# A change to a kernel

A Trainium2 kernel in Tile. Each change is traced through the code before it is run; then its result is given, and at the end why.

## The kernel

This version passes the check below. Parts that the changes do not touch are left out, as marked.

~~~python
from contextlib import ExitStack
import numpy as np
import concourse.bass as bass
import concourse.tile as tile
from concourse import mybir
from concourse.masks import make_identity
from concourse._compat import with_exitstack
F32 = mybir.dt.float32
I32 = mybir.dt.int32
U32 = mybir.dt.uint32
AF = mybir.ActivationFunctionType
ALU = mybir.AluOpType
PSUM = bass.MemoryType.PSUM
DRAM = bass.MemoryType.DRAM
P = 128
H = 128
W = 128
HW = H * W
R = 4
N = R * W
NBLK = H // R
KK = 9
NST = 16
NDIR = 4
DTR = 4
HALF = P // 2
Q = 32
NG = 4
# ... lines 29 to 34 left out
ROWS = 16
BPS = ROWS // R
SB = 8
BPB = SB // R
# ... lines 39 to 49 left out
def row_span(y0, shift, top, rows=R):
    lo, hi = max(0, -(y0 + shift)), min(rows, H - (y0 + shift))
    if lo >= hi:
        return None
    return slice(lo, hi), slice(y0 + lo + shift - top, y0 + hi + shift - top)
def keep_order(tc, started):
    last = {}
    for ins in tc.nc.cur_bb.bb.instructions[started:]:
        before = last.get(ins.engine)
        if before is not None:
            tc.add_manual_dep(
                ins,
                before,
# ... lines 63 to 66 left out
def staged(n, steps):
    for t in range(n + max(lag for lag, _ in steps)):
        for lag, what in steps:
            if 0 <= t - lag < n:
                what(t - lag)
                yield (t + 1) / (n + max(lag for lag, _ in steps))
@with_exitstack
def conv_preact_kernel(ctx: ExitStack, tc: tile.TileContext, a: dict, nb: int):
    nc = tc.nc
    x_in, out = a["x"], a["out"]
    const = ctx.enter_context(tc.tile_pool(name="const", bufs=1))
    small = ctx.enter_context(tc.tile_pool(name="small", bufs=2))
    dram = ctx.enter_context(tc.tile_pool(name="dram", bufs=2, space=DRAM))
    hp = ctx.enter_context(tc.tile_pool(name="sch", bufs=4))
    bp = ctx.enter_context(tc.tile_pool(name="scb", bufs=2))
    sp = ctx.enter_context(tc.tile_pool(name="scp", bufs=2))
    pss = ctx.enter_context(tc.tile_pool(name="scps", bufs=1, space=PSUM))
    psb = ctx.enter_context(tc.tile_pool(name="bgps", bufs=1, space=PSUM))
    def load(pool, src, shape, name, **kw):
        t = pool.tile(shape, F32, name=name, **kw)
        nc.sync.dma_start(t, src)
# ... lines 88 to 93 stand in the diff
    nc.scalar.preload_act_table_set(LOG_EXP)
# ... lines 95 to 100 stand in the diff
    def col(i):
        return vec[:, i : i + 1]
    def eps_col(value, name):
        t = const.tile([P, 1], F32, name=name)
        nc.vector.memset(t, value)
        return t
    gn_eps = eps_col(GN_EPS, "gn_eps")
    pre_eps = eps_col(PRE_EPS, "pre_eps")
    out_eps = eps_col(OUT_EPS, "out_eps")
    minus = eps_col(-1.0, "minus")
    zero = const.tile([P, 2 * P], F32, name="zero")
    nc.vector.memset(zero, 0.0)
    xdt = load(const, a["xdt"], [DTR, NDIR, P], "xdt_sb")
    dtt = load(const, a["dtt"], [DTR, NDIR, P], "dtt_sb")
    wd = const.tile([P, NDIR, P], F32, name="wd")
    for k in range(NDIR):
# ... lines 117 to 119 left out
    neg_a = load(const, a["alog"], [P, NDIR, NST], "neg_a")
    nc.scalar.activation(neg_a, neg_a, AF.Exp)
    nc.vector.tensor_scalar_mul(neg_a, neg_a, -1.0)
    ds = const.tile([P, 1], F32, name="ds")
    nc.vector.reduce_sum(ds, vec[:, V_DS : V_DS + NDIR], axis=mybir.AxisListType.X)
    def blk(t, i):
        return t[:, i * N : (i + 1) * N]
    def rows_of(t, y, n):
        return t[:, y * W : (y + n) * W].rearrange("p (r w) -> p r w", w=W)
    def flat(t):
        return t.rearrange("p r w -> p (r w)")
    def rsqrt(dst, src, eps):
        nc.scalar.activation(dst, src, AF.Ln, bias=eps)
        nc.scalar.activation(dst, dst, AF.Exp, scale=-0.5)
    def gn_affine(stats):
# ... lines 135 to 141 left out
        nc.vector.scalar_tensor_tensor(e, d, d, mv[:, 1:2], ALU.mult, ALU.add)
# ... lines 143 to 147 left out
        nc.vector.scalar_tensor_tensor(sh, pm, -1.0, sc, ALU.mult, ALU.mult)
# ... lines 149 to 151 left out
    def image(name, parts=P):
        return dram.tile([parts, HW], F32, name=name)
    def layer0_table(st):
        xb = x_in[st["b"]].rearrange("c h w -> c (h w)")
        stats = new_stats(st["b"], 0)
        table = dram.tile([TW * TW, 4 * P], F32, name="table")
        tv = table.rearrange("(y x) (q c) -> y x q c", x=TW, q=4)
        xnd = image("xnd")
        with ExitStack() as s:
            lp = s.enter_context(tc.tile_pool(name="l0l", bufs=2))
            got = {}
            def fetch(j):
                got[j] = load(lp, xb[:, 2 * j * N : 2 * (j + 1) * N], [P, 2 * N], "xst", bufs=3)
            def measure(j):
                for i in range(2):
                    nc.vector.bn_stats(stats[:, 2 * j + i, :], blk(got[j], i))
            for f in staged(NBLK // 2, [(0, fetch), (2, measure)]):
                yield 0.25 * f
            sc, sh = gn_affine(stats)
            for y, q in ((0, 0), (H, 2)):
                dst = tv[y, :, q : q + 2, :].rearrange("x q c -> x (q c)")
                nc.sync.dma_start(dst[0:W], zero[0:W])
                nc.sync.dma_start(dst[W : W + 1], zero[0:1])
            for x, q, y in ((0, 0, 1), (W, 1, 1), (0, 2, 0), (W, 3, 0)):
                nc.sync.dma_start(tv[y : y + H, x, q, :], zero[:, 0:P])
            yield 0.25
            def fetch_block(i):
                got["x", i] = load(lp, blk(xb, i), [P, N], "xt", bufs=4)
# ... lines 180 to 186 stand in the diff
                    nc.tensor.transpose(
                        pt[:, r * P : (r + 1) * P], got["n", i][:, r * W : (r + 1) * W], ident
                    )
            def put(i):
                y = i * R
                gt = lp.tile([P, R, P], F32, name="gt")
# ... lines 193 to 203 stand in the diff
        table, xnd = st["table"], st["xn"]
        keep, stats_out = image("x1d"), new_stats(st["b"], 1)
        with ExitStack() as s:
            wp = s.enter_context(tc.tile_pool(name="l0w", bufs=1))
            ow = load(wp, a["ow"], [P, KK, Q], "ow_sb")
            ob = load(wp, a["ob"].partition_broadcast(P), [P, Q], "ob_sb")
            w0 = load(wp, a["w0"], [P, KK, P], "w0_sb")
            xbase = load(wp, a["xbase"], [P, KK], "xbase_sb")
            gp = s.enter_context(tc.tile_pool(name="l0g", bufs=5))
            pp = s.enter_context(tc.tile_pool(name="l0p", bufs=2))
            mp = s.enter_context(tc.tile_pool(name="l0m", bufs=1))
            def floor_weights(pos, tag):
                shape = [P, ROWS * KK]
                whole = mp.tile(shape, I32, name=f"whole{tag}")
                nc.vector.tensor_copy(whole, pos)
                low = mp.tile(shape, F32, name=f"low{tag}")
# ... lines 220 to 234 left out
            def fetch_strip(j):
                y0 = j * ROWS
                top, end = max(0, y0 - 1), min(H, y0 + ROWS + 1)
                xs = pp.tile([P, ROWS + 2, W], F32, name="xs", bufs=1)
                nc.sync.dma_start(xs[:, 0 : end - top, :], rows_of(xnd, top, end - top))
                ybase = pp.tile([P, ROWS, KK], F32, name="ybase")
                nc.sync.dma_start(ybase, a["ybase"][y0 : y0 + ROWS].partition_broadcast(P))
                got["s", j] = xs, ybase, top
            def positions(j):
                y0 = j * ROWS
# ... lines 245 to 248 left out
                for t, ty, tx in taps():
                    for q in range(BPS):
                        rs = row_span(y0 + q * R, ty, top)
                        if rs is not None:
                            (ro, rf), (co, cf) = rs, span(tx, W)
                            jobs[q].append((po3[q * Q : (q + 1) * Q, ro, co], ow[:, t, :], xs[:, rf, cf]))
                for n in range(KK):
                    for q in range(BPS):
                        if n < len(jobs[q]):
                            dst, wt, src = jobs[q][n]
                            nc.tensor.matmul(dst, wt, src, start=n == 0, stop=n == len(jobs[q]) - 1)
# ... lines 260 to 267 left out
                off = mp.tile([P, ROWS, Q], F32, name="off")
                nc.vector.tensor_tensor(
                    off,
                    pt.rearrange("p (n c) -> p n c", c=Q),
                    ob.unsqueeze(1).to_broadcast([P, ROWS, Q]),
# ... lines 273 to 275 left out
                nc.scalar.activation(mask, off[:, :, 18:27], AF.Exp, scale=-1.0)
                yield
                got_axis = []
                for axis in range(2):
                    pos = mp.tile([P, ROWS, KK], F32, name=f"pos{axis}")
                    nc.vector.tensor_scalar(
                        pos, off[:, :, axis:18:2], -MAX_OFF, MAX_OFF, ALU.max, ALU.min
                    )
                    base = ybase if axis == 0 else xbase.unsqueeze(1).to_broadcast([P, ROWS, KK])
                    nc.vector.tensor_tensor(pos, pos, base, ALU.add)
                    got_axis.append((yield from floor_weights(pos.rearrange("p r k -> p (r k)"), axis)))
# ... lines 287 to 294 left out
                nc.vector.scalar_tensor_tensor(hy, hy, float(TW), hx, ALU.mult, ALU.add)
# ... lines 296 to 305 left out
            def gather(n):
                i, k, j, q = where(n)
                if k == 0:
                    got["x", i] = load(pp, blk(xb, i), [P, N], "xres", bufs=3)
                idx = got["i", j][1]
                got["g", n] = g = gp.tile([P, R, 4, P], F32, name="g")
                for r in range(R):
                    m = (r * BPS + q) * KK + k
                    nc.gpsimd.indirect_dma_start(
# ... lines 315 to 317 left out
                        in_offset=bass.IndirectOffsetOnAxis(ap=idx[:, m : m + 1], axis=0),
                    )
            def weigh_low(n):
                i, k, j, q = where(n)
                wv, g = got["i", j][0], got["g", n]
                for r in range(R):
                    for c in range(3):
                        nc.scalar.activation(
                            g[:, r, c, :], g[:, r, c, :], AF.Copy, scale=wv[:, r, q, k, c : c + 1]
                        )
            def weigh(n):
                i, k, j, q = where(n)
                wv, g = got["i", j][0], got.pop(("g", n))
                nc.vector.tensor_tensor(
                    g[:, :, 3, :], g[:, :, 3, :],
                    wv[:, :, q, k, 3:4].to_broadcast([P, R, P]), ALU.mult,
# ... lines 334 to 337 left out
            def turn(n):
                v = got.pop(("v", n))
                got["t", n] = pst = bank(1 + n % 2, "pst")
                for r in range(R):
                    nc.tensor.transpose(pst[:, r * P : (r + 1) * P], v[:, r, :], ident)
            def copy(n):
                got["c", n] = smp = pp.tile([P, N], F32, name="smp")
                nc.scalar.copy(smp, got.pop(("t", n)))
            def project(n):
                i, k, j, q = where(n)
                if k == 0:
                    got["a", i] = bank(0, "acc")
                nc.tensor.matmul(got["a", i], w0[:, k, :], got.pop(("c", n)), start=k == 0, stop=k == KK - 1)
            def add(n):
                i, k, j, q = where(n)
                if k < KK - 1:
                    return
# ... lines 355 to 361 stand in the diff
            yield from ((0.0 for _ in positions(0)))
            steps = [(6, add), (5, copy), (0, gather), (2, weigh_low), (4, turn), (3, weigh), (5, project)]
            for t in range(total + 6):
                f = t / (total + 6)
                if t % per == per - BPS * 2 and t // per + 1 < H // ROWS:
                    fetch_strip(t // per + 1)
                for lag, what in steps:
                    if what is gather and t % per == per - BPS and t // per + 1 < H // ROWS:
                        yield from (f for _ in positions(t // per + 1))
# ... lines 371 to 376 stand in the diff
        x1d, stats = st["x1"], st["stats1"]
        keep, stats_out = image("x2d"), new_stats(st["b"], 2)
        with ExitStack() as s:
            wp = s.enter_context(tc.tile_pool(name="l1w", bufs=1))
            pp = s.enter_context(tc.tile_pool(name="l1p", bufs=2))
            w3 = load(wp, a["w3"], [P, 5, M], "w3_sb")
            w4 = load(wp, a["w4"], [16, M], "w4_sb")
            w5 = load(wp, a["w5"], [16, P], "w5_sb")
            pw = bank(0, "pw")
            nc.tensor.matmul(pw[0:M, 0:P], w4, w5, start=True, stop=True)
            w54 = wp.tile([M, P], F32, name="w54")
            nc.scalar.copy(w54, pw[0:M, 0:P])
            moved = []
            for n in range(2):
                t = wp.tile([M, SB, W], F32, name=f"moved{n}")
                nc.gpsimd.memset(t, 0.0)
                moved.append(t)
            sc, sh = gn_affine(stats)
            got = {}
            def strip(i):
                y0 = i // BPB * SB
                return max(0, y0 - 4), min(H, y0 + SB + 4)
            def fetch(i):
                if i % BPB == 0:
                    top, end = strip(i)
                    got["x", i // BPB] = xr = pp.tile([P, SB + 8, W], F32, name="xr")
                    nc.sync.dma_start(xr[:, 0 : end - top, :], rows_of(x1d, top, end - top))
            def normalise(i):
                j = i // BPB
                top, end = strip(i)
                if i % BPB == 0:
                    got["n", j] = pp.tile([P, SB + 8, W], F32, name="xn1", bufs=3)
                half = (end - top + 1) // 2
                o = slice(0, half) if i % BPB == 0 else slice(half, end - top)
                for y in range(o.start, o.stop, R):
                    sl = slice(y, min(y + R, o.stop))
                    nc.scalar.activation(
                        got["n", j][:, sl, :], got["x", j][:, sl, :], AF.Identity, bias=sh, scale=sc
                    )
            def rows_in(i):
                xn, top = got["n", i // BPB], strip(i)[0]
# ... lines 418 to 420 left out
                for n, (ky, (o, f)) in enumerate(use):
                    nc.tensor.matmul(
                        p1[:, o, :], w3[:, ky, :], xn[:, f, :], start=n == 0, stop=n == len(use) - 1
                    )
            def copy(i):
                j, q = divmod(i, BPB)
                if q == 0:
                    got["t", j] = pp.tile([M, SB, W], F32, name="t")
                nc.scalar.copy(got["t", j][:, q * R : (q + 1) * R, :], got.pop(("p", i)))
            def move(i):
                j, q = divmod(i, BPB)
                if q == BPB - 1:
                    for kx in range(7):
                        o, f = span(3 * kx - 9, W)
                        part = slice(kx * 16, (kx + 1) * 16)
                        nc.sync.dma_start(moved[j % 2][part, :, o], got["t", j][part, :, f])
            def fetch_block(i):
                got["r", i] = load(pp, blk(x1d, i), [P, N], "xr1", bufs=4)
            def columns_in(i):
                j, q = divmod(i, BPB)
                got["q", i] = p2 = bank(1, "p2")
                nc.tensor.matmul(
                    p2, w54, flat(moved[j % 2][:, q * R : (q + 1) * R, :]), start=True, stop=True
                )
            def add(i):
# ... lines 446 to 455 stand in the diff
        x2d, stats = st["x2"], st["stats2"]
        zd, yd = image("zd"), image("yd", HALF)
        urow, ucol = image("urow"), image("ucol")
        low = slice(0, HALF)
        with ExitStack() as s:
            wp = s.enter_context(tc.tile_pool(name="l2w", bufs=1))
            pp = s.enter_context(tc.tile_pool(name="l2p", bufs=2))
            inx = load(wp, a["inx"], [P, P], "inx_sb")
            inz = load(wp, a["inz"], [P, P], "inz_sb")
            convw = load(wp, a["convw"].partition_broadcast(P), [P, KK, P], "convw_sb")
            dww = load(wp, a["dww"], [P, KK], "dww_sb")
            yield 0.0
            diag = wp.tile([P, KK, HALF], F32, name="diag")
            for t in range(KK):
                nc.vector.tensor_mul(convw[:, t, :], convw[:, t, :], inx)
                nc.vector.tensor_scalar_mul(diag[:, t, :], ident[:, 0:HALF], dww[:, t : t + 1])
# ... lines 472 to 481 left out
            def fetch(i):
                if i < NBLK:
                    got["x", i] = load(pp, blk(x2d, i), [P, N], "xr2", bufs=4)
            def centre(i):
                got["d", i] = pd = bank(2, "pd2")
                nc.tensor.matmul(pd, cms, got.pop(("x", i)), start=True, stop=True)
            def square(i):
                pd = got.pop(("d", i))
# ... lines 490 to 496 left out
            def invert(i):
                rsqrt(got["s", i], got.pop(("v", i)), pre_eps)
            def scale(i):
                d = got["d", i]
                nc.gpsimd.tensor_mul(d, d, got.pop(("s", i)))
# ... lines 502 to 505 left out
            def affine(i):
                d = got.pop(("d", i)).rearrange("p (r w) -> p r w", w=W)
                jobs = [(i, slice(1, R + 1), slice(0, R))]
                if i > 0:
                    jobs.append((i - 1, slice(R + 1, R + 2), slice(0, 1)))
                if i + 1 < NBLK:
                    jobs.append((i + 1, slice(0, 1), slice(R - 1, R)))
                for m, to, of in jobs:
                    nc.scalar.activation(
                        window(m)[:, to, :], d[:, of, :], AF.Identity, bias=col(V_PREB), scale=col(V_PREW)
# ... lines 516 to 521 left out
                py3 = py[low].rearrange("p (r w) -> p r w", w=W)
                use = [(t, row_span(i * R, ty, i * R - 1), span(tx, W)) for t, ty, tx in taps()]
                use = [v for v in use if v[1] is not None]
                for n, (t, (ro, rf), (co, cf)) in enumerate(use):
                    first, final = n == 0, n == len(use) - 1
                    nc.tensor.matmul(px3[:, ro, co], convw[:, t, :], win[:, rf, cf], start=first, stop=final)
                    nc.tensor.matmul(py3[:, ro, co], diag[:, t, :], win[:, rf, cf], start=first, stop=final)
                    if n % 2:
                        yield
            def copy(i):
                j, q = divmod(i, BPB)
                if q == 0:
                    got["us", j] = pp.tile([P, SB, W], F32, name="u2")
                    got["zs", j] = pp.tile([P, SB, W], F32, name="z2")
                sl = slice(q * R, (q + 1) * R)
                nc.scalar.activation(
                    flat(got["us", j][:, sl, :]), got.pop(("u", i)), AF.Identity, bias=col(V_CONVB)
# ... lines 539 to 545 stand in the diff
            def finish_strip(i):
                j, q = divmod(i, BPB)
                z = got["zs", j]
                nc.scalar.copy(flat(z[:, q * R : (q + 1) * R, :]), got.pop(("z", i)))
                if q < BPB - 1:
                    return
                u = got.pop(("us", j))
                del got["zs", j]
                y0 = j * SB
                yield
# ... lines 556 to 563 stand in the diff
                o = y0 % CH
# ... lines 565 to 571 stand in the diff
            order = [(0, fetch), (2, centre), (3, spread_variance), pause, pause, (2, square), (3, invert),
                     (4, scale), (7, convolve), (5, affine), pause, (7, copy), (7, gate), pause, pause,
                     (7, finish_strip)]
            for t in range(NBLK + 7):
                f = (t + 1) / (NBLK + 7)
                for step in order:
                    if step is not None:
                        lag, what = step
                        if not 0 <= t - lag < NBLK:
                            continue
                        more = what(t - lag)
# ... lines 583 to 588 stand in the diff
        ys = (image("yrow"), image("ycol"))
        seq = []
        for n, k in enumerate((0, 2, 1, 3)):
            back = k >= 2
            order = reversed(range(NBLK)) if back else range(NBLK)
            seq += [(k, i, back, n % 2 == 1) for i in order]
        carries = {}
        blocks = [{} for _ in seq] + [None]
        def fetch(t):
            if t < len(seq):
                k, i, _, _ = seq[t]
                blocks[t]["u"] = load(sp, blk(us[k % 2], i), [P, N], "u", bufs=3)
        def prepare(t):
            k, i, back, second = seq[t]
            c = blocks[t]
            if k not in carries:
                carries[k] = small.tile([P, NST], F32, name="carry")
                nc.vector.memset(carries[k], 0.0)
            u = c["u"]
            pdt = pss.tile([P, N], F32, name="pdt", tag="misc")
            nc.tensor.matmul(pdt, wd[:, k, :], u, start=True, stop=True)
            yield
# ... lines 611 to 618 stand in the diff
            px = pss.tile([P, N], F32, name="pxbc", tag="misc")
            nc.tensor.matmul(px, xbc[:, k, :], u, start=True, stop=True)
            yield
            one_e = sp.tile([P, N], F32, name="one_e", bufs=1)
            nc.scalar.activation(one_e, e, AF.Identity, bias=1.0)
            yield
            ln = sp.tile([P, N], F32, name="ln", bufs=1)
            nc.scalar.activation(ln, one_e, AF.Ln)
            yield
            nc.scalar.activation(one_e, one_e, AF.Identity, bias=minus)
            yield
            bc = sp.tile([2 * NST, N], F32, name="bc")
# ... lines 631 to 663 stand in the diff
            k, i, back, second = seq[t]
            if g == 0 and half == 0:
                c["y"] = pss.tile([P, N], F32, name="yacc")
            for ng in (2 * half, 2 * half + 1):
                last = g == NG - 1 and ng == NG - 1
                nc.tensor.matmul(
                    c["y"], gather[:, g, :], c["h", g][:, ng, :],
                    start=g == 0 and ng == 0, stop=last and not second,
                )
            if last and second:
                nc.tensor.matmul(c["y"], ident, c["before"], start=False, stop=True)
        def finish(t):
# ... lines 676 to 682 stand in the diff
            h, cb = blocks[t]["h", g], blocks[t]["cb"]
            end = 0 if back else N - 1
            sl = slice(2 * half, 2 * half + 2)
            n = g * NG + 2 * half
            nc.scalar.copy(carries[k][:, n : n + 2].unsqueeze(2), h[:, sl, end : end + 1])
            nc.gpsimd.tensor_mul(h[:, sl, :], h[:, sl, :], cb[:, sl, :])
        for t in range(3):
            fetch(t)
# ... lines 691 to 700 stand in the diff
            c = blocks[t]
            carry = carries[k]
            more = prepare(t + 2) if t + 2 < len(seq) else iter(())
            fetch(t + 3)
            for g in range(NG):
                then = (t, g + 1) if g + 1 < NG else (t + 1, 0)
                soon = (t, g + 2) if g + 2 < NG else (t + 1, g + 2 - NG)
# ... lines 708 to 732 stand in the diff
                        decay(t, g, 3)
                        if before[0] >= 0:
                            sums(*before, 0)
                    if ng == 3:
                        if before[0] >= 0:
                            sums(*before, 1)
                    o, f = h[:, ng, :], c["a", n]
                    if back:
                        o, f = o[:, ::-1], f[:, ::-1]
                    nc.vector.tensor_tensor_scan(o, f, o, carry[:, n : n + 1], ALU.mult, ALU.add)
                    if ng == 3 and then[0] < len(seq):
                        decay(*then, 0)
                    next(more, None)
                    yield (t * NST + n + 1) / slots
            for _ in more:
                pass
        t = len(seq) - 1
        outputs(t, NG - 1, 1)
# ... lines 751 to 756 stand in the diff
        keep, stats_out = image("x3d"), new_stats(st["b"], 3)
        yrow, ycol = st["y"]
        urow = st["u"][0]
        with ExitStack() as s:
            wp = s.enter_context(tc.tile_pool(name="l2tw", bufs=1))
            lp = s.enter_context(tc.tile_pool(name="l2tl", bufs=3))
            pp = s.enter_context(tc.tile_pool(name="l2tp", bufs=2))
            outt = load(wp, a["outt"], [P, P], "outt_sb")
            event = load(wp, a["event"], [P, HALF], "event_sb")
            cmd = wp.tile([P, P], F32, name="cmd")
            nc.vector.tensor_scalar_mul(cmd, cmat, ds)
            po = bank(0, "po0")
            nc.tensor.matmul(po[:, 0:P], outt, cmat, start=True, stop=True)
            ow_w = wp.tile([P, P], F32, name="ow_w")
            nc.vector.tensor_scalar_mul(ow_w, po[:, 0:P], col(V_ONW))
            ow_b = wp.tile([P, P], F32, name="ow_b")
# ... lines 773 to 778 left out
            def fetch(i):
# ... lines 780 to 785 left out
                got["in", i] = (
                    got["c"],
                    load(lp, blk(yrow, i), [P, N], "yrl"),
                    load(lp, blk(urow, i), [P, N], "url"),
                )
            def fetch_gate(i):
                got["z", i] = load(lp, blk(st["z"], i), [P, N], "zl", bufs=5)
                got["y", i] = load(lp, blk(st["y1"], i), [HALF, N], "yl", bufs=5)
            def fetch_skip(i):
                got["x", i] = load(lp, blk(st["x2"], i), [P, N], "xl", bufs=4)
            def centre(i):
                cols, yr, ur = got.pop(("in", i))
# ... lines 798 to 805 left out
            def square(i):
                p = got.pop(("p", i))
# ... lines 808 to 814 left out
            def invert(i):
                rsqrt(got["s", i], got.pop(("v", i)), out_eps)
            def gated(i):
                d = got["d", i]
                nc.gpsimd.tensor_mul(d, d, got.pop(("s", i)))
                nc.gpsimd.tensor_mul(d, d, got["z", i])
            def project(i):
                got["q", i] = pj = bank(2, "pj3")
                nc.tensor.matmul(pj, ow_w, got.pop(("d", i)), start=True, stop=False)
                nc.tensor.matmul(pj, ow_b, got.pop(("z", i)), start=False, stop=False)
                nc.tensor.matmul(pj, evc, got.pop(("y", i)), start=False, stop=True)
            def square_out(i):
                p = got.pop(("q", i))
# ... lines 828 to 830 left out
                nc.scalar.activation(sq, p, AF.Square)
            def spread_out(i):
                got["w", i] = pv = bank(1, "pv4")
                nc.tensor.matmul(pv, jmat, got["t", i], start=True, stop=True)
            def invert_out(i):
                rsqrt(got["t", i], got.pop(("w", i)), pre_eps)
            def scale(i):
                d = got["e", i]
                nc.gpsimd.tensor_mul(d, d, got.pop(("t", i)))
            def affine(i):
                d = got["e", i]
                nc.scalar.activation(d, d, AF.Identity, bias=col(V_POSTB), scale=col(V_POSTW))
            def add(i):
                d = got.pop(("e", i))
                nc.gpsimd.tensor_add(d, d, got.pop(("x", i)))
                got["o", i] = d
# ... lines 847 to 853 stand in the diff
                     (5, project), (6, spread_out), pause, (8, add), pause, (5, square_out),
                     (6, invert_out), (7, scale)]
            for t in range(NBLK + 9):
                for step in order:
                    if step is not None:
                        lag, what = step
                        if not 0 <= t - lag < NBLK:
# ... lines 861 to 866 stand in the diff
        ob = out[st["b"]].rearrange("c h w -> c (h w)")
        with ExitStack() as s:
            wp = s.enter_context(tc.tile_pool(name="l3w", bufs=1))
            pp = s.enter_context(tc.tile_pool(name="l3p", bufs=2))
            w = load(wp, a["w_l3"], [P, KK, P], "w_l3_sb")
            for t in (1, 3, 5, 7):
                nc.vector.tensor_scalar_add(w[:, t, :], w[:, t, :], -THETA)
            nc.vector.tensor_scalar_add(w[:, 4, :], w[:, 4, :], 4.0 * THETA)
            edge = wp.tile([P, P], F32, name="edge")
            nc.vector.memset(edge, -THETA)
            sc, sh = gn_affine(stats)
            got = {}
            def strip(i):
                y0 = i // BPB * SB
                return max(0, y0 - 1), min(H, y0 + SB + 1)
            def fetch(i):
                if i % BPB == 0:
                    top, end = strip(i)
                    got["x", i // BPB] = xr = pp.tile([P, SB + 2, W], F32, name="xr3", bufs=4)
                    nc.sync.dma_start(xr[:, 0 : end - top, :], rows_of(x3d, top, end - top))
            def normalise(i):
                j = i // BPB
                top, end = strip(i)
                if i % BPB == 0:
                    got["n", j] = pp.tile([P, SB + 2, W], F32, name="xn3", bufs=3)
                half = (end - top + 1) // 2
                o = slice(0, half) if i % BPB == 0 else slice(half, end - top)
                nc.scalar.activation(
                    got["n", j][:, o, :], got["x", j][:, o, :], AF.Identity, bias=sh, scale=sc
                )
            def convolve(i):
                y, top = i * R, strip(i)[0]
                xn = got["n", i // BPB]
                got["p", i] = p = bank(i % 3, "p3").rearrange("p (r w) -> p r w", w=W)
                jobs = []
                for t, ty, tx in taps():
                    rs = row_span(y, ty, top)
                    if rs is not None:
                        (ro, rf), (co, cf) = rs, span(tx, W)
                        jobs.append((p[:, ro, co], w[:, t, :], xn[:, rf, cf]))
                at = slice(y - top, y - top + R)
                for x in (0, W - 1):
                    jobs.append((p[:, :, x : x + 1], edge, xn[:, at, x : x + 1]))
                for r, edge_row in ((0, 0), (R - 1, H - 1)):
                    if y + r == edge_row:
                        jobs.append((p[:, r, :], edge, xn[:, y - top + r, :]))
                for n, (dst, wt, src) in enumerate(jobs):
                    nc.tensor.matmul(dst, wt, src, start=n == 0, stop=n == len(jobs) - 1)
                    if n % 3 == 2:
                        yield
            def add(i):
                y, top = i * R, strip(i)[0]
                o = pp.tile([P, N], F32, name="o")
                at = slice(y - top, y - top + R)
# ... lines 921 to 927 stand in the diff
                    fetch(t)
                if 0 <= t - 2 < NBLK:
                    normalise(t - 2)
                    yield f
                if 0 <= t - 5 < NBLK:
                    add(t - 5)
                    yield f
# ... lines 935 to 940 stand in the diff
        for stage, st, w in parts:
            for f in stage(st):
                yield (done + w * f) / total
# ... lines 944 to 955 stand in the diff
    tail = [(layer2_post, 15), (layer3, 19)]
    drain(chain([(f, sts[0], w) for f, w in head]))
    for b in range(nb):
        side = []
        if b > 0:
            side += [(f, sts[b - 1], w) for f, w in tail]
        if b + 1 < nb:
            side += [(f, sts[b + 1], w) for f, w in head]
        together(scan(sts[b]), chain(side) if side else iter(()))
    drain(chain([(f, sts[nb - 1], w) for f, w in tail]))
    keep_order(tc, started)
def layouts(i):
    def c(v):
        return np.ascontiguousarray(v)
    def taps_first(w):
        o, ci, kh, kw = w.shape
        return c(w.transpose(1, 2, 3, 0).reshape(ci, kh * kw, o))
    def rows(v, top, shape):
        z = np.zeros(shape, v.dtype)
        z[top : top + v.shape[0]] = v
        return z
    f = np.float32
    ka = np.arange(KK)
    eye = np.eye(P, dtype=f)
    x = {"x": c(i["x"])}
    ow = np.zeros((P, KK, Q), f)
    ow[:, :, 0:27] = taps_first(i["L0_conv_offset_w"])
    x["ow"] = ow
    x["ob"] = rows(i["L0_conv_offset_b"], 0, (Q,))
    x["w0"] = taps_first(i["L0_conv_weight"])
    x["w3"] = c(i["L1_conv_w3"].transpose(1, 2, 3, 0).reshape(P, 5, 7 * 16))
    x["w4"] = c(np.tile(i["L1_conv_w4"], (1, 7)))
    x["w5"] = c(i["L1_conv_w5"].T)
    x["inx"] = rows(i["L2_conv_in_proj_w"][:P].T, HALF, (P, P))
    x["inz"] = rows(i["L2_conv_in_proj_w"][P:].T, HALF, (P, P))
    x["convw"] = c(i["L2_conv_conv_w"].reshape(P, KK).T)
    x["dww"] = rows(i["L2_conv_dw_w"].reshape(HALF, KK), 0, (P, KK))
    xp = i["L2_conv_x_proj_w"]
    x["xdt"] = c(xp[:, :DTR].transpose(1, 0, 2))
# ... lines 995 to 1002 stand in the diff
    x["w_l3"] = taps_first(i["L3_conv_W"])
    v = [i[n] for n in ("L2_conv_pre_w", "L2_conv_pre_b", "L2_conv_post_w", "L2_conv_post_b", "L2_conv_conv_b",
                        "L2_conv_out_norm_w", "L2_conv_out_norm_b", "L3_conv_b")]
    x["vec"] = c(np.stack(v + list(i["L2_conv_dt_b"]) + list(i["L2_conv_Ds"].reshape(NDIR, P)), axis=1))
    x["gmat"] = np.kron(np.eye(P // 4, dtype=f), np.full((4, 4), 0.25, f))
    x["jmat"] = np.full((P, P), 1.0 / P, f)
# ... lines 1009 to 1015 stand in the diff
    x["xbase"] = (np.arange(W)[:, None] - 1 + ka % 3).astype(f)
    return x
def kernel(**inputs):
    import concourse.bacc as _bacc
    import concourse.tile as _tile
    from concourse import mybir as _mybir
    from concourse.bass_utils import run_bass_kernel_spmd as _run
    arrays = layouts({k: np.asarray(v) for k, v in inputs.items()})
    nc = _bacc.Bacc("TRN2", target_bir_lowering=False, num_devices=1)
    args, feed = {}, {}
    for name, v in arrays.items():
        feed[f"in_{name}_dram"] = v
        args[name] = nc.dram_tensor(f"in_{name}_dram", v.shape, _mybir.dt.from_np(v.dtype), kind="ExternalInput").ap()
    args["out"] = nc.dram_tensor("out_0_dram", arrays["x"].shape, F32, kind="ExternalOutput").ap()
    with _tile.TileContext(nc) as tc:
        conv_preact_kernel(tc, args, arrays["x"].shape[0])
    r = _run(nc, [feed], core_ids=[0])
    return r.results[0]["out_0_dram"]
~~~

## The check

Each version is built for the chip and then run in the instruction-level simulator with its race detector on. The run must end, and the outputs must be finite and agree with the reference within bounds. A version can fail by a data race, a semaphore race, a deadlock, NaN or inf, wrong values, a read of memory that it has not written, or a refusal by the build. The simulator fills memory that was never written with NaN and refuses most reads of bytes that still belong to an earlier tile. Tile gives a tile its slot at its first write; tiles of one tag take their slots in the order in which the code first writes them, while other ready work may be reordered; a deadlock over slots is found when the kernel is built.

## Change 1, to the kernel above

~~~diff
--- before.py
+++ after.py
@@ -88,6 +88,17 @@
         return t
     def bank(which, name):
         return psb.tile([P, N], F32, name=name, tag=f"bank{which}")
+    waiting = []
+    def store(dst, src, after=3):
+        waiting.append([after, dst, src])
+    def tick():
+        for w in waiting:
+            w[0] -= 1
+        while waiting and waiting[0][0] <= 0:
+            nc.sync.dma_start(*waiting.pop(0)[1:])
+    def flush():
+        while waiting:
+            nc.sync.dma_start(*waiting.pop(0)[1:])
     ident = const.tile([P, P], F32, name="ident")
     make_identity(nc, ident)
     started = len(tc.nc.cur_bb.bb.instructions)
@@ -95,6 +106,7 @@
     gmat = load(const, a["gmat"], [P, P], "gmat_sb")
     jmat = load(const, a["jmat"], [P, P], "jmat_sb")
     cmat = load(const, a["cmat"], [P, P], "cmat_sb")
+    spread = load(const, a["spread"], [P, NG, P], "spread_sb")
     gather = load(const, a["gather"], [P, NG, P], "gather_sb")
     xbc = load(const, a["xbc"], [P, NDIR, P], "xbc_sb")
     vec = load(const, a["vec"], [P, NVEC], "vec_sb")
@@ -180,7 +192,7 @@
             def normalise(i):
                 got["n", i] = xn = lp.tile([P, N], F32, name="xn", bufs=3)
                 nc.scalar.activation(xn, got["x", i], AF.Identity, bias=sh, scale=sc)
-                nc.sync.dma_start(blk(xnd, i), xn)
+                store(blk(xnd, i), xn)
             def turn(i):
                 got["t", i] = pt = bank(i % 2, "pt")
                 for r in range(R):
@@ -193,11 +205,12 @@
                 nc.scalar.copy(gt, got["t", i])
                 for q in range(4):
                     ty, tx = y + 1 - q // 2, 1 - q % 2
-                    nc.sync.dma_start(
+                    store(
                         tv[ty : ty + R, tx : tx + W, q, :].rearrange("y x c -> x y c"), gt
                     )
             for f in staged(NBLK, [(4, put), (0, fetch_block), (2, normalise), (3, turn)]):
                 yield 0.25 + 0.75 * f
+            flush()
         st["table"], st["xn"] = table, xnd
     def layer0(st):
         xb = x_in[st["b"]].rearrange("c h w -> c (h w)")
@@ -355,7 +368,7 @@
                 x1 = pp.tile([P, N], F32, name="x1")
                 nc.vector.tensor_add(x1, got.pop(("a", i)), got.pop(("x", i)))
                 nc.vector.bn_stats(stats_out[:, i, :], x1)
-                nc.sync.dma_start(blk(keep, i), x1)
+                store(blk(keep, i), x1)
             total = NBLK * KK
             per = BPS * KK
             fetch_strip(0)
@@ -371,6 +384,7 @@
                     if 0 <= t - lag < total:
                         what(t - lag)
                         yield f
+            flush()
         st["x1"], st["stats1"] = keep, stats_out
     def layer1(st):
         M = 7 * 16
@@ -446,10 +460,11 @@
                 x2 = pp.tile([P, N], F32, name="x2")
                 nc.vector.tensor_add(x2, got.pop(("q", i)), got.pop(("r", i)))
                 nc.vector.bn_stats(stats_out[:, i, :], x2)
-                nc.sync.dma_start(blk(keep, i), x2)
+                store(blk(keep, i), x2)
             steps = [(0, fetch), (9, add), (5, copy), (2, normalise), (4, rows_in), (5, move),
                      (6, fetch_block), (8, columns_in)]
             yield from staged(NBLK, steps)
+            flush()
         st["x2"], st["stats2"] = keep, stats_out
     def layer2_pre(st):
         CH = 32
@@ -539,7 +554,7 @@
                 )
                 yt = pp.tile([HALF, N], F32, name="yt")
                 nc.scalar.copy(yt, got.pop(("y", i))[low])
-                nc.sync.dma_start(blk(yd, i), yt)
+                store(blk(yd, i), yt)
             def gate(i):
                 got["z", i] = pz = bank(2, "pz")
                 nc.tensor.matmul(pz, inz, flat(got.pop(("w", i))[:, 1 : R + 1, :]), start=True, stop=True)
@@ -556,8 +571,8 @@
                 nc.scalar.activation(u, u, AF.Silu)
                 nc.scalar.activation(z, z, AF.Silu)
                 nc.scalar.preload_act_table_set(LOG_EXP)
-                nc.sync.dma_start(rows_of(urow, y0, SB), u)
-                nc.sync.dma_start(rows_of(zd, y0, SB), z)
+                store(rows_of(urow, y0, SB), u)
+                store(rows_of(zd, y0, SB), z)
                 yield
                 if y0 % CH == 0:
                     got["c"] = pp.tile([P, W, CH], F32, name="cols", bufs=1)
@@ -565,7 +580,7 @@
                 nc.scalar.copy(got["c"][:, :, o : o + SB].rearrange("p w h -> p h w"), u)
                 if (y0 + SB) % CH == 0:
                     c0 = y0 + SB - CH
-                    nc.sync.dma_start(
+                    store(
                         ucol.rearrange("p (w h) -> p w h", h=H)[:, :, c0 : c0 + CH], got["c"]
                     )
             pause = None
@@ -583,6 +598,7 @@
                         if more is not None:
                             yield from (f for _ in more)
                     yield f
+            flush()
         st["z"], st["y1"], st["u"] = zd, yd, (urow, ucol)
     def scan(st):
         us = st["u"]
@@ -611,8 +627,7 @@
             dtb = col(V_DTB + k)
             e = sp.tile([P, N], F32, name="e", bufs=1)
             nc.scalar.activation(e, pdt, AF.Abs, bias=dtb)
-            steps = sp.tile([P, 2, N], F32, name="steps")
-            delta, du = steps[:, 0, :], steps[:, 1, :]
+            delta = sp.tile([P, N], F32, name="delta")
             nc.scalar.activation(delta, pdt, AF.Relu, bias=dtb)
             yield
             nc.scalar.activation(e, e, AF.Exp, scale=-1.0)
@@ -631,33 +646,34 @@
             nc.scalar.copy(bc, px[0 : 2 * NST])
             nc.gpsimd.tensor_sub(e, e, one_e)
             c["bc"] = bcd = dram.tile([2, NST, N], F32, name="bcd", bufs=4)
-            nc.sync.dma_start(bcd.rearrange("j s t -> (j s) t"), bc)
+            store(bcd.rearrange("j s t -> (j s) t"), bc)
             yield
             nc.gpsimd.tensor_add(ln, ln, e)
             yield
             nc.gpsimd.tensor_add(delta, delta, ln)
+            c["steps"] = sd = dram.tile([P, N], F32, name="stepsd", bufs=4)
+            store(sd, delta)
             yield
-            yield
-            nc.vector.tensor_mul(du, delta, u)
-            yield
-            c["steps"] = sd = dram.tile([P, 2, N], F32, name="stepsd", bufs=4)
-            nc.sync.dma_start(sd, steps)
-        def spread_step(t, g):
-            p = sp.tile([P, 2, N], F32, name="spread", bufs=3)
-            src = blocks[t]["steps"][g * Q : (g + 1) * Q].rearrange("c j t -> c (j t)")
-            nc.sync.dma_start(p, src.unsqueeze(0).to_broadcast([P // Q, Q, 2 * N]))
-            blocks[t]["p", g] = p
+            c["du"] = du = sp.tile([P, N], F32, name="du", bufs=3)
+            nc.gpsimd.tensor_mul(du, delta, u)
+        def spread_inputs(t, g):
+            blocks[t]["pdu", g] = p = pss.tile([P, N], F32, name="dub")
+            nc.tensor.matmul(p, spread[:, g, :], blocks[t]["du"], start=True, stop=True)
+        def spread_steps(t, g):
+            blocks[t]["p", g] = p = sp.tile([P, N], F32, name="spread", bufs=4)
+            src = blocks[t]["steps"][g * Q : (g + 1) * Q]
+            nc.sync.dma_start(p, src.unsqueeze(1).to_broadcast([Q, P // Q, N]))
         def spread_states(t, what):
-            p = bp.tile([P, NG, N], F32, name=what)
-            src = blocks[t]["bc"][("bb", "cb").index(what)].rearrange("(n s) t -> n s t", n=NG)
-            for n in range(NG):
-                nc.sync.dma_start(p[:, n, :], src[n].unsqueeze(1).to_broadcast([P // Q, Q, N]))
-            blocks[t][what] = p
+            blocks[t][what] = p = bp.tile([P, NG, N], F32, name=what)
+            src = blocks[t]["bc"][("bb", "cb").index(what)].rearrange("(s n) t -> s (n t)", n=NG)
+            nc.sync.dma_start(
+                p.rearrange("p n t -> p (n t)"), src.unsqueeze(0).to_broadcast([Q, P // Q, NG * N])
+            )
         def decay(t, g, ng):
             k = seq[t][0]
             n = g * NG + ng
-            pa = pss.tile([P, N], F32, name="pa", bufs=3)
-            nc.scalar.activation(pa, blocks[t]["p", g][:, 0, :], AF.Exp, scale=neg_a[:, k, n : n + 1])
+            pa = pss.tile([P, N], F32, name="pa", bufs=2)
+            nc.scalar.activation(pa, blocks[t]["p", g], AF.Exp, scale=neg_a[:, k, n : n + 1])
             blocks[t]["a", n] = pa
         def sums(t, g, half):
             c = blocks[t]
@@ -676,7 +692,7 @@
             k, i, back, second = seq[t]
             y = sp.tile([P, N], F32, name="y")
             nc.scalar.copy(y, blocks[t]["y"])
-            nc.sync.dma_start(blk(ys[k % 2], i), y)
+            store(blk(ys[k % 2], i), y)
             blocks[t] = None
         def outputs(t, g, half):
             k, i, back, second = seq[t]
@@ -691,10 +707,12 @@
         for t in range(2):
             for _ in prepare(t):
                 pass
+        flush()
         for what in ("bb", "cb"):
             spread_states(0, what)
         for g in range(2):
-            spread_step(0, g)
+            spread_steps(0, g)
+        spread_inputs(0, 0)
         decay(0, 0, 0)
         slots = len(seq) * NST
         for t, (k, i, back, second) in enumerate(seq):
@@ -708,25 +726,27 @@
                 before = (t, g - 1) if g else (t - 1, NG - 1)
                 c["h", g] = h = hp.tile([P, NG, N], F32, name="h", bufs=3)
                 nc.vector.tensor_tensor(
-                    h, c["p", g][:, 1, :].unsqueeze(1).to_broadcast([P, NG, N]), c["bb"], ALU.mult
+                    h, c["pdu", g].unsqueeze(1).to_broadcast([P, NG, N]), c["bb"], ALU.mult
                 )
                 if before[0] >= 0:
                     outputs(*before, 1)
                 if soon[0] < len(seq):
-                    spread_step(*soon)
+                    spread_steps(*soon)
                 decay(t, g, 1)
                 if g == 1:
                     if t > 0:
                         finish(t - 1)
                     if t + 1 < len(seq):
                         spread_states(t + 1, "bb")
-                    if second:
-                        c["before"] = load(sp, blk(ys[k % 2], i), [P, N], "before")
                 if g == 2 and t + 1 < len(seq):
                     spread_states(t + 1, "cb")
+                if g == 3 and second:
+                    c["before"] = load(sp, blk(ys[k % 2], i), [P, N], "before")
                 for ng in range(NG):
                     n = g * NG + ng
                     if ng == 1:
+                        if then[0] < len(seq):
+                            spread_inputs(*then)
                         decay(t, g, 2)
                     if ng == 2:
                         outputs(t, g, 0)
@@ -751,6 +771,7 @@
         sums(t, 3, 0)
         sums(t, 3, 1)
         finish(t)
+        flush()
         st["y"] = ys
     def layer2_post(st):
         CH = 16
@@ -847,7 +868,7 @@
             def measure(i):
                 d = got.pop(("o", i))
                 nc.vector.bn_stats(stats_out[:, i, :], d)
-                nc.sync.dma_start(blk(keep, i), d)
+                store(blk(keep, i), d)
             pause = None
             order = [(0, fetch), (1, fetch_gate), (5, fetch_skip), (2, centre), (3, spread_variance), pause,
                      (9, measure), (8, affine), pause, (2, square), (3, invert), (4, gated),
@@ -861,6 +882,7 @@
                             continue
                         what(t - lag)
                     yield (t + 1) / (NBLK + 9)
+            flush()
         st["x3"], st["stats3"] = keep, stats_out
     def layer3(st):
         x3d, stats = st["x3"], st["stats3"]
@@ -921,7 +943,7 @@
                 nc.vector.scalar_tensor_tensor(
                     o, flat(got.pop(("p", i))), col(V_B3), flat(got["x", i // BPB][:, at, :]), ALU.add, ALU.add
                 )
-                nc.sync.dma_start(blk(ob, i), o)
+                store(blk(ob, i), o)
             for t in range(NBLK + 6):
                 f = (t + 1) / (NBLK + 6)
                 if t < NBLK:
@@ -935,6 +957,7 @@
                 if 0 <= t - 4 < NBLK:
                     yield from (f for _ in convolve(t - 4))
                     yield f
+            flush()
     def chain(parts):
         total = sum(w for _, _, w in parts)
         done = 0.0
@@ -944,12 +967,13 @@
             done += w
     def drain(gen):
         for _ in gen:
-            pass
+            tick()
     def together(main, side):
         at = 0.0
         for f in main:
             while at < f:
                 at = next(side, 1.0)
+            tick()
         drain(side)
     sts = [{"b": b} for b in range(nb)]
     head = [(layer0_table, 8), (layer0, 46), (layer1, 12), (layer2_pre, 36)]
@@ -995,8 +1019,8 @@
     x["dtt"] = c(i["L2_conv_dt_w"].transpose(2, 0, 1))
     x["xbc"] = np.zeros((P, NDIR, P), f)
     x["xbc"][:, :, 0 : 2 * NST] = xp[:, DTR:].transpose(2, 0, 1)
-    al = i["L2_conv_A_logs"].reshape(NDIR, NG, Q, NG, NST // NG)
-    x["alog"] = c(al.transpose(4, 2, 0, 1, 3).reshape(P, NDIR, NST))
+    al = i["L2_conv_A_logs"].reshape(NDIR, NG, Q, P // Q, NG)
+    x["alog"] = c(al.transpose(2, 3, 0, 1, 4).reshape(P, NDIR, NST))
     ow = np.zeros((P, P), f)
     ow[:, 1::2] = i["L2_conv_out_proj_w"].T
     x["outt"] = c(ow.T)
@@ -1009,7 +1033,8 @@
     x["cmat"] = eye - x["jmat"]
     x["gather"] = np.zeros((P, NG, P), f)
     for g in range(NG):
-        x["gather"][:, g, g * Q : (g + 1) * Q] = np.tile(np.eye(Q, dtype=f), (P // Q, 1))
+        x["gather"][:, g, g * Q : (g + 1) * Q] = np.repeat(np.eye(Q, dtype=f), P // Q, axis=0)
+    x["spread"] = c(x["gather"].transpose(2, 1, 0))
     x["event"] = c((np.repeat(np.eye(HALF, dtype=f), 2, axis=1) * (np.arange(P) % 2 == 0).astype(f)).T)
     x["ybase"] = (np.arange(H)[:, None] - 1 + ka // 3).astype(f)
     x["ybase"] = c(x["ybase"].reshape(H // ROWS, BPS, R, KK).transpose(0, 2, 1, 3).reshape(H, KK))
~~~

### Trace

1. The hunks, in order.
- New `waiting`, `store`, `tick`, `flush`: DMA stores on `nc.sync` are traced three ticks late.
- New const `spread` [128, 4, 128] fp32.
- layer0_table: stores of `xn` (bufs 3) and `gt` (bufs 2) deferred; `flush()`.
- layer0, layer1: `x1`, `x2` (bufs 2) deferred; `flush()`.
- layer2_pre: `yt`, `u`, `z` (bufs 2) and `got["c"]` (`cols`, bufs 1) deferred; `flush()`.
- prepare: `steps` split into `delta` and `du` (bufs 3, on GpSimd); `bcd` and `stepsd` stores deferred.
- `spread_inputs` (matmul into PSUM tag `dub`), `spread_steps` (bufs 4), new `spread_states` layout, `pa` bufs 3 to 2.
- finish: `y` store deferred; `flush()` in prologue and epilogue.
- Scan loop: `h` reads `pdu` from PSUM; `before` load moved from g=1 to g=3.
- layer2_post, layer3: `d`, `o` deferred; `flush()`.
- `drain` and `together` call `tick()`.
- layouts: `alog`, `gather`, `spread` reordered.

2. Tick timing. `store` enters with 3. In `drain` each yield brings one tick, so a store made before yield T is traced after yield T+2, before the code of step T+3. In `together`, `tick()` runs once per main yield, after `while at < f: at = next(side, 1.0)`. Side yields in that `while` loop bring no tick of their own.

3. PSUM count. Before: misc 1, yacc 1, pa 3, bank0 to bank2 3, total 8. After: misc 1, yacc 1, dub 1, pa 2, banks 3, total 8. It fits.

4. Layout. Partition p = q*4+s. `spread_steps` source [Q, 4, N] gives p channel g*32+q. `gather[p, g, g*32+q]` is 1 for q = p//4 through `np.repeat`. `spread[c, g, p] = gather[p, g, c]`, so the matmul gives `pdu[p] = du[g*32 + p//4]`. `"(s n) t -> s (n t)"` gives p state s*4+n. `alog` is reshaped (k, g, q, s, n) and transposed to (q, s, k, g, n): partition q*4+s, column g*4+n, state s*4+n. All four agree.

5. Operands. `tensor_tensor(h, pdu, bb)` has one PSUM input, which the Trainium skill (PSUM — Partial Sum Buffer) allows as the maximum for VectorE. `tensor_mul(du, delta, u)` on GpSimd is all SBUF. The `dub` matmul writes 512 fp32, one bank, with `start=True`.

6. Scan, DRAM read after write. `prepare(t+2)` advances by `next(more, None)` once per state, 16 per block. `bcd` and `stepsd` are stored within about ten yields and traced three ticks on. Their first readers are `spread_steps(t+2, 0)` at block t+1, g=2, and `spread_states` at block t+1, g=1, both later. For blocks 0 and 1, `flush()` precedes `spread_states(0, what)`.
The moved `before`: at t=32 (k=2, i=31), `finish(31)` runs at g=1 before the ng loop and stores yrow block 31. Three yields trace the store, inside g=1. The load at g=3 follows, and `sums(32, 3, 1)` reads it at block 33, g=0. t=96 matches. The move from g=1 to g=3 closes this one.

7. Scan slots. `keep_order` chains each engine in trace order, so it is enough that a slot's readers are traced before the write that reuses it.
- `pa`, bufs 2: a0 earlier, a1 before the ng loop, scan 0; at ng=1 a2 takes a0's slot, already read; scan 1; a3 takes a1's slot; scan 2, scan 3; next a0 takes a2's slot. No write waits on a later read.
- `dub`, bufs 1: `spread_inputs(*then)` at ng=1 follows the `h` read at the top of g. On TensorE it sits ahead of `sums(*before, 0)`. `h` waits only on the slot three groups back, whose sums were traced one group earlier.
- `du`, bufs 3: du(t+2) is written in block t, and du(t-1) had its last read in block t-1, g=2.
- `delta`, `bc`, `y`, bufs 2: 16 ticks separate uses.

8. Head drain, `gt`. Pool `l0l` has bufs 2, and `staged` yields after each step. The order is `put(t-4)`, `fetch_block(t)`, `normalise(t-2)`, `turn(t-3)`. For t < 32 `put` is followed by at least three yields, so its stores are traced in the same trip. In the tail: t=33 has put(29), normalise(31), turn(30), three ticks. t=34 has put(30), turn(31), two ticks. t=35 has put(31), which needs gt(29)'s slot, stored at t=33. `flush()` takes the rest. `xn` (bufs 3) has more room.

9. Head drain, a cycle through the sync queue? In layer1 `add(i)` is followed by copy, normalise and further yields. In the tail add(29) at t=38 has add and columns_in(30), two ticks; t=39 gives the third at add(30). add(31) needs x2(29)'s slot, traced by then. `cols` (bufs 1) is rewritten at the next strip's `finish_strip`, two trips and more than 20 yields later. Layer3 has `add`, convolve yields and normalise per trip, above three ticks. The drains hold.

10. Side stages under `together`. Main has 128*16 = 2048 yields, so each tick moves `f` by 1/2048 = 0.00049. The input shape is not printed; the case nb ≥ 2 is traced.
For b=0 the side is head, total weight 102. layer0_table's second phase spans 0.75*8/102 = 0.0588 over 36 trips, 0.00163 per trip, 3.3 ticks. `staged` yields the same fraction for every step of one trip. The first `next` runs `put` and lifts `at` past f; about three ticks pass; then the other steps and the next `put` run in one burst. So puts are 3 or 4 ticks apart, and gt(i) is stored before put(i+2).
With head and tail together (total 136, nb ≥ 3) the trip is 0.0441/36 = 0.00123, 2.5 ticks. Two trips give 5 ticks, at least 3, so bufs 2 still holds.
The first phase has no stores. At the joint, `yield 0.25` is followed by t=0 to 3 without puts.

11. Other side stages at total 136: layer1 12/136/41 = 4.4 ticks per trip; layer2_post 15/136/41 = 5.5; layer3 19/136/38 = 7.5; layer2_pre 36/136/39 = 13.9. In layer0 `add` stores once per 9 steps, 21 ticks. For `cols`, the store and the next `pp.tile(... "cols")` write are two trips apart, about 28 ticks. Every reuse comes after its store is traced.

12. Shared `flush()`. A side flush also traces pending scan stores, and the scan's flush traces side stores. Each was queued after its producer, so earlier tracing is harmless. Each stage flushes inside its `ExitStack`, before the pools close and before the next stage loads. Is a source rewritten between `store` and its DMA? `delta` is only read by `du`; `u` only by the `cols` copy; `bc`, `y`, `d`, `o` are final.

13. SBUF. `spread` const +2 KiB; steps 8 KiB becomes delta 4 plus du 6; the spread tag goes from 12 to 8 KiB. Net 0.

14. DMA shape. `spread_states` writes a [128, 2048] tile from a [32, 4, 2048] source with a zero step outermost; element counts match at 262144. The Trainium skill (DMA: Bandwidth & Descriptors) lets a source repeat, and each destination element is named once.

15. Weighing. No certain fault appeared. The riskiest new access is the `before` load of yrow block 31 at t=32, closed by `if g == 3 and second:`, eight ticks after `finish(t - 1)`. Next is `gt` reuse at 5 ticks against a delay of 3. The remaining risk lies in left-out lines and slot waits across interleaved stages. The version is expected to pass.

Verdict before the run: it passes the check (chance of passing: 72 in 100).

### Result

The version passed the check.

## Why change 1 passed

A near version produced NaN or inf:

~~~text
NonfiniteError: yrow_14786 has 65536 nan elements, 100%
~~~

From that version to this one:

~~~diff
--- before.py
+++ after.py
@@ -739,8 +739,8 @@
                     if t + 1 < len(seq):
                         spread_states(t + 1, "bb")
-                    if second:
-                        c["before"] = load(sp, blk(ys[k % 2], i), [P, N], "before")
                 if g == 2 and t + 1 < len(seq):
                     spread_states(t + 1, "cb")
+                if g == 3 and second:
+                    c["before"] = load(sp, blk(ys[k % 2], i), [P, N], "before")
                 for ng in range(NG):
                     n = g * NG + ng
~~~

Tile orders conflicting accesses by the order in which they are traced. With `store(dst, src, after=3)` the write of a DRAM image is traced three ticks after the call, or at an earlier `flush()`, so every read of that image that needs this write must be traced later than that. This rule comes from the code, and the message confirms it.

The tightest place is the turn from direction 0 to direction 2. At t=32 (k=2, i=31), `finish(t - 1)` runs at g=1 and queues yrow block 31, the block that the backward pass needs first.

In the near version `c["before"] = load(sp, blk(ys[k % 2], i), [P, N], "before")` stands a few lines after `finish`, with no tick between. The load is traced ahead of the store and reads unwritten DRAM. The message matches: 65536 elements are 128 × 512, one whole block of `yrow`, all NaN.

The kernel before the change had the same load at g=1. There `finish` issued `nc.sync.dma_start(blk(ys[k % 2], i), y)` at once, so the write came first.

In this version `if g == 3 and second:` puts the load 8 ticks after `finish`, and the store is traced at the third. t=96 does the same for `ycol`. On a chip the near version would likely add stale bytes into block 31 (not run).

The trace in hindsight. Step 6 decided it: the store from `finish(31)` is traced after three yields, and the load at g=3 comes eight ticks after `finish`.

Step 9 is false once: "Layer3 has `add`, convolve yields and normalise per trip, above three ticks". At t=36 `add(31)` has one yield and neither of the others, and at t=37 neither step runs. `flush()` covers the last store.

Step 7 miscounts once: the sums of the `h` slot three groups back are traced through `before` in group g-2, two groups ahead of the new write, not one. Step 15 ranks `gt` reuse at 5 ticks next, but `x2` in the layer1 tail under `drain` is closer: four ticks lie between add(29) and add(31), still at least 3.

Step 10 assumed nb ≥ 2 with no printed shape. Step 7 assumed what `keep_order` does in its left-out lines.

The pass settles the slot-wait doubts for this build and simulator run. It tests the side stages under `together` only if nb ≥ 2, which is not printed.

To carry over. When a change defers the tracing of DMA stores, list every read of the stored DRAM block and count the ticks between the `store` call and that read. Start where a reversed pass first reads the block that the forward pass wrote last.
